# A change to a kernel

A Trainium2 kernel in Tile for eight cores. Each change is traced through the code before it is run; then its result is given, and at the end why.

## The inputs

From the reference program:

~~~python
kernel_name = 'mk_cond_resid_d1_seqx_r2_f8b336'
_drawn_inputs = setup_float32
def setup_float32(seed: int=0):
    np.random.seed(seed)
    _w = jnp.asarray
    def _rec_inputs():
        import jax
        import jax.numpy as jnp
        _rk = jax.random.key(0)
        x = -0.000125 + 0.9999 * jax.random.normal(jax.random.fold_in(_rk, 1), (4, 1024, 1024), jnp.float32)
        _lenS = 1024 - jax.random.randint(jax.random.fold_in(_rk, 7), (4,), 0, max(1, 1024 // 4) + 1, jnp.int32)
        _lenS2 = 1024 - jax.random.randint(jax.random.fold_in(_rk, 8), (4,), 0, max(1, 1024 // 4) + 1, jnp.int32)
        cond_2048 = 7.82532e-05 + 0.0100527 * jax.random.normal(jax.random.fold_in(_rk, 11), (4, 1024), jnp.float32)
        return (x, cond_2048)
    x, cond_2048 = _rec_inputs()
    def _L0_cond_setup():
        import jax, jax.numpy as jnp
        import numpy as np
        NUM_BLOCKS = 8
        NUM_LAYERS = 4
        EPS = 1e-06
        key = jax.random.key(0)
        ks = jax.random.split(key, 6)
        B, S, H = (4, 2048, 1024)
        inputs = jax.random.normal(ks[0], (B, S, H), dtype=jnp.float32)
        query_vectors = jax.random.normal(ks[1], (NUM_LAYERS, H), dtype=jnp.float32) * 0.01
        lim = float(np.sqrt(6.0 / (H + H)))
        Wk = jax.random.uniform(ks[2], (H, H), minval=-lim, maxval=lim, dtype=jnp.float32)
        Wo = jax.random.uniform(ks[3], (H, H), minval=-lim, maxval=lim, dtype=jnp.float32)
        rms_weight = jnp.ones((H,), dtype=jnp.float32)
        ln_gamma = jnp.ones((H,), dtype=jnp.float32)
        ln_beta = jnp.zeros((H,), dtype=jnp.float32)
        return {'inputs': inputs, 'layer_idx': 1, 'rms_weight': rms_weight, 'query_vectors': query_vectors, 'Wk': Wk, 'Wo': Wo, 'ln_gamma': ln_gamma, 'ln_beta': ln_beta}
    _L0_cond_all = _L0_cond_setup()
    _L0_cond_in = {k: v for k, v in _L0_cond_all.items() if k in ('rms_weight', 'Wk', 'Wo', 'ln_gamma', 'ln_beta')}
    del _L0_cond_all
    return {'x': x, 'cond_2048': cond_2048, 'L0_cond_rms_weight': _L0_cond_in['rms_weight'], 'L0_cond_Wk': _L0_cond_in['Wk'], 'L0_cond_Wo': _L0_cond_in['Wo'], 'L0_cond_ln_gamma': _L0_cond_in['ln_gamma'], 'L0_cond_ln_beta': _L0_cond_in['ln_beta']}
def setup_float32(seed=0):
    import zlib
    import numpy as np
    out = dict(_drawn_inputs(seed))
    spreads = {'L0_cond_rms_weight': (1.0, 0.6),
     'L0_cond_ln_gamma': (1.0, 0.2),
     'L0_cond_ln_beta': (0.0, 0.1)}
    factors = {}
    for name, (base, spread) in spreads.items():
        noise = np.random.default_rng([zlib.crc32(name.encode()), seed]).standard_normal(out[name].shape)
        drawn = base * np.exp(spread * noise) if base else spread * noise
        out[name] = jnp.asarray(drawn.astype(out[name].dtype))
    for name, factor in factors.items():
        out[name] = (out[name] * factor).astype(out[name].dtype)
    return out
def setup_inputs():
    return {k: jnp.asarray(v).astype(jnp.bfloat16) for k, v in setup_float32(0).items()}
~~~

## The kernel

This version passes the check below.

~~~python
from concourse import mybir, bass
from concourse.libnrt import ArmIdentity
from concourse.masks import make_identity
from concourse.kernels.custom_comms.operand import get_peer_info
AX8 = ("core_a", "core_b", "hbm")
BF = mybir.dt.bfloat16
F32 = mybir.dt.float32
ACT = mybir.ActivationFunctionType
ALU = mybir.AluOpType
AXL = mybir.AxisListType
POOL = mybir.EngineType.Pool
SP = mybir.EngineType.SP
H = 1024
R8 = 8
CH = 8
def input_shard_spec():
    return {
        "x": (None, AX8, None),
        "cond_2048": (None, AX8),
        "L0_cond_rms_weight": (AX8,),
        "L0_cond_Wk": (AX8, None),
        "L0_cond_Wo": (AX8, None),
    }
def kernel(tc, ins, outs):
    nc = tc.nc
    x, out = ins["x"], outs[0]
    phys = {ArmIdentity(k, n=128).logical: ArmIdentity(k, n=128).pa for k in range(128)}
    groups = [[0], [1], [2, 3]]
    HALF = [slice(0, 512), slice(512, 1024)]
    def send_mask(info):
        mask = info.peer_dma_mask
        return mask
    def after(inst, dep):
        tc.add_manual_dep(
            inst.ins, dep.ins.name,
            mybir.DependencyInfo(mybir.DependencyClass.Sync, mybir.DependencyReason.DATA),
            reason="keep the DMA engines free for the exchange",
        )
    with (
        tc.sbuf_pool(name="sb", bufs=1) as sb,
        tc.tile_pool(name="ps", bufs=1, space=bass.MemoryType.PSUM) as ps,
        tc.tile_pool(name="ps_s", bufs=2, space=bass.MemoryType.PSUM) as ps_s,
        tc.manual_schedule(),
    ):
        xs = [sb.tile([128, H], BF, name=f"x{b}") for b in range(4)]
        wk = [sb.tile([128, 512], BF, name=f"wk{h}") for h in range(2)]
        wo = [sb.tile([128, 512], BF, name=f"wo{h}") for h in range(2)]
        rq = sb.tile([128, 2], BF, name="rq")
        gam = sb.tile([128, H], BF, name="gam")
        grow = sb.tile([1, H], BF, name="grow")
        bet = sb.tile([128, H], BF, name="bet")
        nc.sync.dma_start(out=xs[0][:], in_=x[0])
        for h in range(2):
            nc.sync.dma_start(out=wk[h][:], in_=ins["L0_cond_Wk"][:, HALF[h]])
        nc.sync.dma_start(out=rq[:, 0:1], in_=ins["L0_cond_rms_weight"][:].unsqueeze(1))
        nc.sync.dma_start(out=rq[:, 1:2], in_=ins["cond_2048"][1].unsqueeze(1))
        for h in range(2):
            nc.sync.dma_start(out=wo[h][:], in_=ins["L0_cond_Wo"][:, HALF[h]])
        nc.sync.dma_start(out=grow[:], in_=ins["L0_cond_ln_gamma"][:].unsqueeze(0))
        nc.scalar.preload_act_table_set("natural_log_exp_and_others")
        zero = sb.tile([128, 512], BF, name="zero")
        nc.vector.memset(zero[:], 0.0)
        ones_c = sb.tile([128, 1], BF, name="ones_c")
        nc.vector.memset(ones_c[:], 1.0)
        inv_h = sb.tile([128, 24], BF, name="inv_h")
        nc.vector.memset(inv_h[:], 1.0 / H)
        ones_r = sb.tile([32, 128], BF, name="ones_r")
        nc.vector.memset(ones_r[:], 1.0)
        eps = sb.tile([128, 1], F32, name="eps")
        nc.vector.memset(eps[:], 1e-6)
        ident = sb.tile([128, 128], BF, name="ident")
        make_identity(nc, ident[:])
        ident32 = sb.tile([32, 32], F32, name="ident32")
        make_identity(nc, ident32[:])
        def per_group(name, shape, dt):
            return [sb.tile(shape(len(g)), dt, name=f"{name}{i}") for i, g in enumerate(groups)]
        bl = per_group("bl", lambda nb: [128, nb * CH], BF)
        ball = per_group("ball", lambda nb: [128, R8, nb * CH], BF)
        stl = per_group("stl", lambda nb: [128, 16 * nb], BF)
        stall = per_group("stall", lambda nb: [128, R8, 16 * nb], BF)
        pwl = per_group("pwl", lambda nb: [8 * nb, 128], BF)
        pwall = per_group("pwall", lambda nb: [8 * nb, R8, 128], BF)
        res0 = [sb.tile([128, 512], BF, name=f"res0_{h}") for h in range(2)]
        res = [None] + [sb.tile([128, H], BF, name=f"res{b}") for b in range(1, 4)]
        early = (1, 2, 4, 5, 6)
        rcv = [[None] + [sb.tile([128, H], BF, name=f"rcv{b}_{r}") for r in range(1, 8)] for b in range(4)]
        rch = {r: [sb.tile([128, 512], BF, name=f"rch{r}_{h}") for h in range(2)] for r in early}
        xb = [sb.tile([128, H], BF, name=f"xb{b}") for b in range(4)]
        wkT = [sb.tile([128, 4, 128], BF, name=f"wkT{h}") for h in range(2)]
        woT = [sb.tile([128, 4, 128], BF, name=f"woT{h}") for h in range(2)]
        rwq = sb.tile([128, 1], F32, name="rwq")
        warm = ps.tile([128, 512], F32, name="warm", tag="A0")
        for _ in range(5):
            nc.tensor.matmul(warm[:], zero[:, 0:128], zero[:], start=True, stop=True)
        nc.tensor.matmul(warm[:, 0:128], zero[:, 0:128], zero[:, 0:128], start=True, stop=True)
        shared = [t[:] for t in ball + stall + pwall]
        shared += [t[:] for bb in rcv for t in bb[1:]] + [t[:] for rr in rch.values() for t in rr]
        with tc.collective(replica_groups=[list(range(8))], shared_outs=shared, sems=9 + 1 + 2 + 7 * 4 + 5) as cc:
            sem_b, sem_s, sem_p = cc.sems[0:3], cc.sems[3:6], cc.sems[6:9]
            told = cc.sems[9]
            sent = {8: cc.sems[10], 16: cc.sems[11]}
            it = iter(cc.sems[12:])
            sem_t = [[None] + [next(it) for _ in range(7)] for b in range(4)]
            sem_h = {r: next(it) for r in early}
            def bcast(dst, src, sem):
                cc.remote_dma_broadcast_einops(
                    dst[:], src[:], remote_sem=sem, local_sem=told, repeat="R p f -> S p R f")
                if src is not pwl[-1]:
                    told_inc(src)
                cc.wait_inc(sem, 16, acquire=[dst[:]])
            def told_inc(src, block=False):
                cc.wait_inc(
                    told, nc.gpsimd.remote_dma_broadcast_local_sem_inc, acquire_for_writing=[src[:]],
                    block_collective=block)
            def sums_mm(i, pb, which):
                for k in which:
                    for c in range(CH):
                        nc.tensor.matmul(
                            pb[:, k * CH + c: k * CH + c + 1],
                            xs[groups[i][k]][:, c * 128:(c + 1) * 128], ones_c[:], start=True, stop=True)
            def busy(into, count, width):
                for _ in range(count):
                    nc.tensor.matmul(into[:, 512 - width:512], zero[:, 0:128], zero[:, 0:width], start=True, stop=True)
            def transpose(w, h):
                pt = ps.tile([128, 4, 128], BF, name="pt", tag=f"C{h}")
                for c in range(4):
                    nc.tensor.transpose(pt[:, c, :], w[h][:, c * 128:(c + 1) * 128], ident[:])
                return pt
            def bview(i):
                return ball[i][:].rearrange("p r (b c) -> p c (r b)", c=CH)
            def keys_mm(i):
                pk = ps_s.tile([128, 8 * len(groups[i])], F32, name="pk", tag="sm")
                for c in range(CH):
                    nc.tensor.matmul(pk[:], wkT[c // 4][:, c % 4, :], bview(i)[:, c], start=(c == 0), stop=(c == CH - 1))
                return pk
            def key_stats(i, pk):
                n = 8 * len(groups[i])
                if i == 0:
                    kc = sb.tile([128, n], F32, name="kc")
                    op = nc.vector.tensor_copy(out=kc[:], in_=pk[:])
                    nc.vector.tensor_tensor(out=stl[i][:, 0:n], in0=kc[:], in1=kc[:], op=ALU.mult)
                    nc.vector.tensor_scalar(out=stl[i][:, n:2 * n], in0=kc[:], scalar1=rwq[:, 0:1], scalar2=None, op0=ALU.mult)
                else:
                    nc.scalar.activation(out=stl[i][:, 0:n], in_=pk[:], func=ACT.Square)
                    op = nc.scalar.activation(out=stl[i][:, n:2 * n], in_=pk[:], func=ACT.Copy, scale=rwq[:, 0:1])
                bcast(stall[i], stl[i], sem_s[i])
                return op
            def stats_mm(i, idle=0):
                n = 8 * len(groups[i])
                pst = ps_s.tile([128, 512], F32, name="pst", tag="sm")
                busy(pst, idle, 256)
                for r in range(R8):
                    nc.tensor.matmul(pst[0:n, 0:2 * n], inv_h[:, 0:n], stall[i][:, r], start=(r == 0), stop=(r == R8 - 1))
                return pst[0:n, 0:2 * n]
            def pw_mm(i):
                pp = ps_s.tile([8 * len(groups[i]), 128], F32, name="pp", tag="sm")
                for c in range(CH):
                    nc.tensor.matmul(pp[:], bview(i)[:, c], woT[c // 4][:, c % 4, :], start=(c == 0), stop=(c == CH - 1))
                return pp
            def pw_send(i, pp):
                op = nc.scalar.copy(out=pwl[i][:], in_=pp[:])
                bcast(pwall[i], pwl[i], sem_p[i])
                return op
            class Softmax:
                def __init__(self, i):
                    self.i, self.nb = i, len(groups[i])
                    self.n = n = 8 * self.nb
                    nb = self.nb
                    self.lnv = sb.tile([n, n], F32, name=f"lnv{i}")
                    self.rst = sb.tile([n, n], F32, name=f"rst{i}")
                    self.s = sb.tile([n, 8, nb], F32, name=f"s{i}")
                    self.nm = sb.tile([n, nb], F32, name=f"nm{i}")
                    self.e = sb.tile([n, 8, nb], F32, name=f"e{i}")
                    self.ej = sb.tile([n, 8, nb], F32, name=f"ej{i}")
                    self.es = sb.tile([n, nb], F32, name=f"es{i}")
                    self.ed = sb.tile([n, nb], F32, name=f"ed{i}")
                def rstd(self, pst):
                    self.pst = pst
                    nc.scalar.activation(out=self.lnv[:], in_=pst[:, 0:self.n], func=ACT.Ln, bias=eps[0:self.n, 0:1])
                    nc.scalar.activation(out=self.rst[:], in_=self.lnv[:], func=ACT.Exp, scale=-0.5)
                def score(self):
                    nc.vector.tensor_tensor(
                        out=self.s[:].rearrange("n j b -> n (j b)"), in0=self.pst[:, self.n:2 * self.n], in1=self.rst[:],
                        op=ALU.mult)
                def top(self):
                    nc.vector.tensor_reduce(
                        out=self.nm[:], in_=self.s[:].rearrange("n j b -> n b j"), axis=AXL.X, op=ALU.max, negate=True)
                def exp(self, k=0):
                    nc.scalar.activation(
                        out=self.e[:, :, k], in_=self.s[:, :, k], func=ACT.Exp, bias=self.nm[:, k:k + 1],
                        accum_out=self.es[:, k:k + 1])
                def own(self, k=0):
                    idv = ident32[0:self.n, 0:self.n].rearrange("n (j b) -> n j b", b=self.nb)
                    nc.vector.reciprocal(self.es[:, k:k + 1], self.es[:, k:k + 1])
                    nc.vector.scalar_tensor_tensor(
                        out=self.ej[:, :, k], in0=self.e[:, :, k], scalar=1.0, in1=idv[:, :, k],
                        op0=ALU.mult, op1=ALU.mult, accum_out=self.ed[:, k:k + 1])
                def weights(self, k=0):
                    lh = sb.tile([self.n, 128], BF, name=f"lh{self.i}_{k}")
                    nc.vector.tensor_scalar(
                        out=lh[:], in0=ones_r[0:self.n], scalar1=self.ed[:, k:k + 1], scalar2=self.es[:, k:k + 1],
                        op0=ALU.mult, op1=ALU.mult)
                    return lh
            def y_x(b):
                y = [ps.tile([128, 512], F32, name=f"y{h}", tag=f"{'AC'[b % 2]}{h}") for h in range(2)]
                for h in range(2):
                    nc.tensor.matmul(y[h][:], ident[:], xs[b][:, HALF[h]], start=True, stop=False)
                return y
            def bcast_row(row):
                pg = [ps.tile([128, 512], F32, name=f"pg{h}", tag=f"C{h}") for h in range(2)]
                for h in range(2):
                    nc.tensor.matmul(pg[h][:], ones_r[0:1], row[:, HALF[h]], start=True, stop=True)
                return pg
            def xb_add(b):
                nc.vector.tensor_tensor(out=xb[b][:], in0=xs[b][:], in1=bet[:], op=ALU.add)
            def p_mm(i, y, lh):
                pwf = pwall[i][:].rearrange("n r f -> n (r f)")
                for h in range(2):
                    nc.tensor.matmul(y[h][:], lh[:], pwf[:, HALF[h]], start=False, stop=True)
            class Rows:
                def __init__(self, b, y):
                    self.b, self.y = b, y
                    self.mv = sb.tile([128, 2], F32, name=f"mv{b}")
                    self.rs = sb.tile([128, 1], F32, name=f"rs{b}")
                    self.nmr = sb.tile([128, 1], F32, name=f"nmr{b}")
                    self.z = [sb.tile([128, 512], BF, name=f"z{b}_{h}") for h in range(2)]
                    self.dst = [res0[h][:] if b == 0 else res[b][:, HALF[h]] for h in range(2)]
                def stats(self):
                    bn = sb.tile([128, 2, 6], F32, name=f"bn{self.b}")
                    for h in range(2):
                        nc.vector.bn_stats(out=bn[:, h], in_=self.y[h][:])
                    nc.vector.bn_aggr(out=self.mv[:], in_=bn[:].rearrange("p a b -> p (a b)"))
                def rstd(self):
                    lv = sb.tile([128, 1], F32, name=f"lv{self.b}")
                    nc.scalar.activation(out=lv[:], in_=self.mv[:, 1:2], func=ACT.Ln, bias=eps[:, 0:1])
                    nc.scalar.activation(out=self.rs[:], in_=lv[:], func=ACT.Exp, scale=-0.5)
                def centre(self):
                    nc.vector.scalar_tensor_tensor(
                        out=self.z[0][:], in0=self.y[0][:], scalar=self.mv[:, 0:1], in1=gam[:, HALF[0]],
                        op0=ALU.subtract, op1=ALU.mult)
                def shift(self):
                    nc.vector.tensor_scalar(
                        out=self.nmr[:], in0=self.mv[:, 0:1], scalar1=self.rs[:, 0:1], scalar2=-1.0,
                        op0=ALU.mult, op1=ALU.mult)
                def first(self):
                    nc.vector.scalar_tensor_tensor(
                        out=self.dst[0], in0=self.z[0][:], scalar=self.rs[:, 0:1], in1=xb[self.b][:, HALF[0]],
                        op0=ALU.mult, op1=ALU.add)
                def norm(self):
                    nc.scalar.activation(
                        out=self.z[1][:], in_=self.y[1][:], func=ACT.Identity, scale=self.rs[:, 0:1], bias=self.nmr[:, 0:1])
                def gain(self):
                    nc.vector.tensor_tensor(out=self.z[1][:], in0=self.z[1][:], in1=gam[:, HALF[1]], op=ALU.mult)
                def second(self):
                    nc.vector.tensor_tensor(out=self.dst[1], in0=self.z[1][:], in1=xb[self.b][:, HALF[1]], op=ALU.add)
            def send(b, h=0):
                for arm in tc.SwitchCoreId([POOL], n=128):
                    r = arm.logical % 8
                    base = arm.logical - r
                    if r == 0:
                        for s in range(1, 8):
                            inc = send_mask(get_peer_info(phys[base + s], arm.pa)).bit_count()
                            if b == 0 and s in early:
                                cc.wait_inc(sem_h[s] if h else sem_t[0][s], inc, acquire=[rch[s][h][:]])
                            elif b == 0:
                                cc.wait_inc(sem_t[0][s], inc, acquire=[rcv[0][s][:, HALF[h]]])
                            else:
                                cc.wait_inc(sem_t[b][s], inc, acquire=[rcv[b][s][:]])
                        continue
                    info = get_peer_info(arm.pa, phys[base])
                    if b == 0 and r in early:
                        dst, src, sem = rch[r][h][:], res0[h][:], sem_h[r] if h else sem_t[0][r]
                    elif b == 0:
                        dst, src, sem = rcv[0][r][:, HALF[h]], res0[h][:], sem_t[0][r]
                    else:
                        dst, src, sem = rcv[b][r][:], res[b][:], sem_t[b][r]
                    mask = send_mask(info)
                    cc.remote_dma(
                        dst, src, remote_sem=sem, local_sem=sent[mask.bit_count()], pid=info.peer_pid,
                        routing_id=info.peer_routing_id, dma_engine_mask=mask)
                    cc.wait_inc(
                        sent[mask.bit_count()], mask.bit_count(), acquire_for_writing=[src], block_collective=b == 3)
            pb0 = ps_s.tile([128, CH], F32, name="pb", tag="sm")
            sums_mm(0, pb0, [0])
            busy(warm, 1, 128)
            bl0 = nc.vector.tensor_copy(out=bl[0][:], in_=pb0[:])
            bcast(ball[0], bl[0], sem_b[0])
            after(nc.sync.dma_start(out=xs[1][:], in_=x[1]), bl0)
            pt = transpose(wk, 0)
            nc.vector.tensor_copy(out=wkT[0][:], in_=pt[:])
            pt = ps.tile([128, 2, 128], BF, name="pt", tag="C1")
            for c in range(2):
                nc.tensor.transpose(pt[:, c, :], wk[1][:, c * 128:(c + 1) * 128], ident[:])
            nc.scalar.copy(out=wkT[1][:, 0:2], in_=pt[:])
            pt = ps.tile([128, 2, 128], BF, name="pt", tag="B0")
            for c in range(2):
                nc.tensor.transpose(pt[:, c, :], wk[1][:, (c + 2) * 128:(c + 3) * 128], ident[:])
            nc.vector.tensor_copy(out=wkT[1][:, 2:4], in_=pt[:])
            busy(warm, 2, 128)
            nc.vector.scalar_tensor_tensor(
                out=rwq[:], in0=rq[:, 0:1], scalar=float(H), in1=rq[:, 1:2], op0=ALU.mult, op1=ALU.mult)
            pk = keys_mm(0)
            pt0 = transpose(wo, 0)
            pt1 = transpose(wo, 1)
            kq = key_stats(0, pk)
            after(nc.sync.dma_start(out=bet[:], in_=ins["L0_cond_ln_beta"][:].partition_broadcast(128)), kq)
            nc.scalar.copy(out=woT[0][:], in_=pt0[:])
            nc.vector.tensor_copy(out=woT[1][:], in_=pt1[:])
            sm = [Softmax(i) for i in range(3)]
            y = y_x(0)
            pp = pw_mm(0)
            pst = stats_mm(0)
            pwc = pw_send(0, pp)
            for b in (2, 3):
                after(nc.sync.dma_start(out=xs[b][:], in_=x[b]), pwc)
            pb = ps_s.tile([128, CH], F32, name="pb", tag="sm")
            sums_mm(1, pb, [0])
            nc.vector.tensor_copy(out=bl[1][:], in_=pb[:])
            bcast(ball[1], bl[1], sem_b[1])
            pg = bcast_row(grow)
            idle = ps.tile([128, 512], F32, name="idle", tag="B1")
            busy(idle, 1, 384)
            sm[0].rstd(pst)
            sm[0].score()
            sm[0].top()
            sm[0].exp()
            nc.scalar.copy(out=gam[:, HALF[0]], in_=pg[0][:])
            sm[0].own()
            lh = sm[0].weights()
            pk = keys_mm(1)
            busy(idle, 1, 384)
            key_stats(1, pk)
            nc.scalar.copy(out=gam[:, HALF[1]], in_=pg[1][:])
            p_mm(0, y, lh)
            xb_add(0)
            rows = Rows(0, y)
            rows.stats()
            y = y_x(1)
            pst = stats_mm(1)
            pp = pw_mm(1)
            sm[1].rstd(pst)
            rows.rstd()
            pb = ps_s.tile([128, 2 * CH], F32, name="pb", tag="sm")
            sums_mm(2, pb, [0, 1])
            busy(idle, 2, 512)
            pw_send(1, pp)
            nc.scalar.copy(out=bl[2][:], in_=pb[:])
            bcast(ball[2], bl[2], sem_b[2])
            rows.centre()
            sm[1].score()
            rows.shift()
            rows.norm()
            rows.first()
            send(0, 0)
            sm[1].top()
            sm[1].exp()
            rows.gain()
            sm[1].own()
            rows.second()
            lh = sm[1].weights()
            pk = keys_mm(2)
            pp = pw_mm(2)
            p_mm(1, y, lh)
            key_stats(2, pk)
            pw_send(2, pp)
            send(0, 1)
            xb_add(1)
            pst = stats_mm(2)
            y_next = y_x(2)
            sm[2].rstd(pst)
            for b in range(1, 4):
                rows = Rows(b, y)
                rows.stats()
                rows.rstd()
                if b == 1:
                    sm[2].score()
                rows.centre()
                if b == 1:
                    sm[2].top()
                rows.shift()
                rows.norm()
                rows.first()
                if b == 1:
                    sm[2].exp(0)
                    sm[2].exp(1)
                rows.gain()
                if b < 3:
                    y = y_next
                    sm[2].own(b - 1)
                rows.second()
                if b == 3:
                    told_inc(pwl[-1], block=True)
                send(b)
                if b < 3:
                    p_mm(2, y, sm[2].weights(b - 1))
                    xb_add(b + 1)
                    if b == 1:
                        y_next = y_x(3)
        def store(b, r, src, cols=slice(0, H)):
            nc.sync.dma_start(out=out[b, r * 128:(r + 1) * 128, cols], in_=src[:])
        def halves(r):
            return res0 if r == 0 else rch[r]
        order = (1, 2, 4, 5, 6, 3, 7)
        stores = [(0, r, halves(r)[0], HALF[0]) for r in (0, 1, 2, 4)]
        stores += [(0, r, halves(r)[h], HALF[h]) for r, h in ((0, 1), (5, 0), (6, 0))]
        stores += [(0, r, halves(r)[1], HALF[1]) for r in (1, 2, 4, 5, 6)]
        stores += [(0, r, rcv[0][r]) for r in (3, 7)]
        stores += [(b, r, rcv[b][r] if r else res[b]) for b in range(1, 4) for r in (0,) + order]
        for part in (stores[:-4], stores[-4:]):
            for arm in tc.SwitchCoreId([SP], n=128):
                if arm.logical % 8 == 0:
                    for each in part:
                        store(*each)
            if part[-1] is not stores[-1]:
                nc.sync.keepalive_nop([nc.sync.lower_ap(t[:]) for t in ball + stall + pwall + [src for b, r, src, *_ in part if r]])
~~~

## The check

Each version is built for the chip and then run in the instruction-level simulator with its race detector on. The run must end, and the outputs must be finite and agree with the reference within bounds. A version can fail by a data race, a semaphore race, a deadlock, NaN or inf, wrong values, a read of memory that it has not written, or a refusal by the build. The simulator fills memory that was never written with NaN and refuses most reads of bytes that still belong to an earlier tile. Tile gives a tile its slot at its first write; tiles of one tag take their slots in the order in which the code first writes them, while other ready work may be reordered; a deadlock over slots is found when the kernel is built.

## Change 1, to the kernel above

~~~diff
--- before.py
+++ after.py
@@ -16,8 +16,6 @@
 def input_shard_spec():
     return {
         "x": (None, AX8, None),
-        "cond_2048": (None, AX8),
-        "L0_cond_rms_weight": (AX8,),
         "L0_cond_Wk": (AX8, None),
         "L0_cond_Wo": (AX8, None),
     }
@@ -45,17 +43,18 @@
         xs = [sb.tile([128, H], BF, name=f"x{b}") for b in range(4)]
         wk = [sb.tile([128, 512], BF, name=f"wk{h}") for h in range(2)]
         wo = [sb.tile([128, 512], BF, name=f"wo{h}") for h in range(2)]
-        rq = sb.tile([128, 2], BF, name="rq")
+        rq = sb.tile([8, 2, 128], BF, name="rq")
         gam = sb.tile([128, H], BF, name="gam")
         grow = sb.tile([1, H], BF, name="grow")
-        bet = sb.tile([128, H], BF, name="bet")
+        brow = sb.tile([1, H], BF, name="brow")
         nc.sync.dma_start(out=xs[0][:], in_=x[0])
         for h in range(2):
             nc.sync.dma_start(out=wk[h][:], in_=ins["L0_cond_Wk"][:, HALF[h]])
-        nc.sync.dma_start(out=rq[:, 0:1], in_=ins["L0_cond_rms_weight"][:].unsqueeze(1))
-        nc.sync.dma_start(out=rq[:, 1:2], in_=ins["cond_2048"][1].unsqueeze(1))
+        nc.sync.dma_start(out=rq[:, 0], in_=ins["L0_cond_rms_weight"][:].rearrange("(r p) -> r p", p=128))
+        nc.sync.dma_start(out=rq[:, 1], in_=ins["cond_2048"][1].rearrange("(r p) -> r p", p=128))
         for h in range(2):
             nc.sync.dma_start(out=wo[h][:], in_=ins["L0_cond_Wo"][:, HALF[h]])
+        nc.sync.dma_start(out=brow[:], in_=ins["L0_cond_ln_beta"][:].unsqueeze(0))
         nc.sync.dma_start(out=grow[:], in_=ins["L0_cond_ln_gamma"][:].unsqueeze(0))
         nc.scalar.preload_act_table_set("natural_log_exp_and_others")
         zero = sb.tile([128, 512], BF, name="zero")
@@ -83,18 +82,28 @@
         res0 = [sb.tile([128, 512], BF, name=f"res0_{h}") for h in range(2)]
         res = [None] + [sb.tile([128, H], BF, name=f"res{b}") for b in range(1, 4)]
         early = (1, 2, 4, 5, 6)
+        pairs = {(5, 0), (1, 1), (5, 1)}
         rcv = [[None] + [sb.tile([128, H], BF, name=f"rcv{b}_{r}") for r in range(1, 8)] for b in range(4)]
-        rch = {r: [sb.tile([128, 512], BF, name=f"rch{r}_{h}") for h in range(2)] for r in early}
+        rch = {}
+        for h in range(2):
+            for r in early:
+                if (r, h) in pairs:
+                    rcp = sb.tile([128, 2, 512], BF, name=f"rcp{r}_{h}")
+                    rch[r, h], rch[r + 1, h] = rcp[:, 0], rcp[:, 1]
+                    rch[r, h, "pair"] = rcp[:]
+                elif (r, h) not in rch:
+                    rch[r, h] = sb.tile([128, 512], BF, name=f"rch{r}_{h}")[:]
         xb = [sb.tile([128, H], BF, name=f"xb{b}") for b in range(4)]
         wkT = [sb.tile([128, 4, 128], BF, name=f"wkT{h}") for h in range(2)]
         woT = [sb.tile([128, 4, 128], BF, name=f"woT{h}") for h in range(2)]
-        rwq = sb.tile([128, 1], F32, name="rwq")
+        rwq = sb.tile([8, 128], F32, name="rwq")
+        rwqT = sb.tile([128, 8, 16], BF, name="rwqT")
         warm = ps.tile([128, 512], F32, name="warm", tag="A0")
         for _ in range(5):
             nc.tensor.matmul(warm[:], zero[:, 0:128], zero[:], start=True, stop=True)
         nc.tensor.matmul(warm[:, 0:128], zero[:, 0:128], zero[:, 0:128], start=True, stop=True)
         shared = [t[:] for t in ball + stall + pwall]
-        shared += [t[:] for bb in rcv for t in bb[1:]] + [t[:] for rr in rch.values() for t in rr]
+        shared += [t[:] for bb in rcv for t in bb[1:]] + [t for k, t in rch.items() if len(k) == 3 or (k not in pairs and (k[0] - 1, k[1]) not in pairs)]
         with tc.collective(replica_groups=[list(range(8))], shared_outs=shared, sems=9 + 1 + 2 + 7 * 4 + 5) as cc:
             sem_b, sem_s, sem_p = cc.sems[0:3], cc.sems[3:6], cc.sems[6:9]
             told = cc.sems[9]
@@ -136,22 +145,24 @@
             def key_stats(i, pk):
                 n = 8 * len(groups[i])
                 if i == 0:
-                    kc = sb.tile([128, n], F32, name="kc")
-                    op = nc.vector.tensor_copy(out=kc[:], in_=pk[:])
-                    nc.vector.tensor_tensor(out=stl[i][:, 0:n], in0=kc[:], in1=kc[:], op=ALU.mult)
-                    nc.vector.tensor_scalar(out=stl[i][:, n:2 * n], in0=kc[:], scalar1=rwq[:, 0:1], scalar2=None, op0=ALU.mult)
+                    op = nc.vector.tensor_copy(out=stl[i][:, n:2 * n], in_=pk[:])
+                    nc.vector.tensor_tensor(
+                        out=stl[i][:, 0:n], in0=stl[i][:, n:2 * n], in1=stl[i][:, n:2 * n], op=ALU.mult)
                 else:
                     nc.scalar.activation(out=stl[i][:, 0:n], in_=pk[:], func=ACT.Square)
-                    op = nc.scalar.activation(out=stl[i][:, n:2 * n], in_=pk[:], func=ACT.Copy, scale=rwq[:, 0:1])
+                    op = nc.scalar.copy(out=stl[i][:, n:2 * n], in_=pk[:])
                 bcast(stall[i], stl[i], sem_s[i])
                 return op
-            def stats_mm(i, idle=0):
+            def stats_mm(i):
                 n = 8 * len(groups[i])
-                pst = ps_s.tile([128, 512], F32, name="pst", tag="sm")
-                busy(pst, idle, 256)
+                psq = ps_s.tile([128, 512], F32, name="psq", tag="sm")
+                pdot = ps.tile([128, 512], F32, name="pdot", tag="B0")
                 for r in range(R8):
-                    nc.tensor.matmul(pst[0:n, 0:2 * n], inv_h[:, 0:n], stall[i][:, r], start=(r == 0), stop=(r == R8 - 1))
-                return pst[0:n, 0:2 * n]
+                    nc.tensor.matmul(psq[0:n, 0:n], inv_h[:, 0:n], stall[i][:, r, 0:n], start=(r == 0), stop=(r == R8 - 1))
+                for r in range(R8):
+                    nc.tensor.matmul(
+                        pdot[0:n, 0:n], rwqT[:, r, 0:n], stall[i][:, r, n:2 * n], start=(r == 0), stop=(r == R8 - 1))
+                return psq[0:n, 0:n], pdot[0:n, 0:n]
             def pw_mm(i):
                 pp = ps_s.tile([8 * len(groups[i]), 128], F32, name="pp", tag="sm")
                 for c in range(CH):
@@ -176,11 +187,11 @@
                     self.ed = sb.tile([n, nb], F32, name=f"ed{i}")
                 def rstd(self, pst):
                     self.pst = pst
-                    nc.scalar.activation(out=self.lnv[:], in_=pst[:, 0:self.n], func=ACT.Ln, bias=eps[0:self.n, 0:1])
+                    nc.scalar.activation(out=self.lnv[:], in_=pst[0], func=ACT.Ln, bias=eps[0:self.n, 0:1])
                     nc.scalar.activation(out=self.rst[:], in_=self.lnv[:], func=ACT.Exp, scale=-0.5)
                 def score(self):
                     nc.vector.tensor_tensor(
-                        out=self.s[:].rearrange("n j b -> n (j b)"), in0=self.pst[:, self.n:2 * self.n], in1=self.rst[:],
+                        out=self.s[:].rearrange("n j b -> n (j b)"), in0=self.pst[1], in1=self.rst[:],
                         op=ALU.mult)
                 def top(self):
                     nc.vector.tensor_reduce(
@@ -211,8 +222,18 @@
                 for h in range(2):
                     nc.tensor.matmul(pg[h][:], ones_r[0:1], row[:, HALF[h]], start=True, stop=True)
                 return pg
-            def xb_add(b):
-                nc.vector.tensor_tensor(out=xb[b][:], in0=xs[b][:], in1=bet[:], op=ALU.add)
+            def xb_mm(b, tags):
+                pxb = [(ps_s if tags[h] == "sm" else ps).tile([128, 512], F32, name=f"pxb{h}", tag=tags[h]) for h in range(2)]
+                for h in range(2):
+                    nc.tensor.matmul(pxb[h][:], ident[:], xs[b][:, HALF[h]], start=True, stop=False)
+                    nc.tensor.matmul(pxb[h][:], ones_r[0:1], brow[:, HALF[h]], start=False, stop=True)
+                return pxb
+            def xb_copy(b, pxb):
+                for h in range(2):
+                    if b == 0:
+                        nc.vector.tensor_copy(out=xb[b][:, HALF[h]], in_=pxb[h][:])
+                    else:
+                        nc.scalar.copy(out=xb[b][:, HALF[h]], in_=pxb[h][:])
             def p_mm(i, y, lh):
                 pwf = pwall[i][:].rearrange("n r f -> n (r f)")
                 for h in range(2):
@@ -246,13 +267,13 @@
                     nc.vector.scalar_tensor_tensor(
                         out=self.dst[0], in0=self.z[0][:], scalar=self.rs[:, 0:1], in1=xb[self.b][:, HALF[0]],
                         op0=ALU.mult, op1=ALU.add)
-                def norm(self):
+                def norm(self, h=1):
                     nc.scalar.activation(
-                        out=self.z[1][:], in_=self.y[1][:], func=ACT.Identity, scale=self.rs[:, 0:1], bias=self.nmr[:, 0:1])
-                def gain(self):
-                    nc.vector.tensor_tensor(out=self.z[1][:], in0=self.z[1][:], in1=gam[:, HALF[1]], op=ALU.mult)
-                def second(self):
-                    nc.vector.tensor_tensor(out=self.dst[1], in0=self.z[1][:], in1=xb[self.b][:, HALF[1]], op=ALU.add)
+                        out=self.z[h][:], in_=self.y[h][:], func=ACT.Identity, scale=self.rs[:, 0:1], bias=self.nmr[:, 0:1])
+                def gain(self, h=1):
+                    nc.vector.tensor_tensor(out=self.z[h][:], in0=self.z[h][:], in1=gam[:, HALF[h]], op=ALU.mult)
+                def second(self, h=1):
+                    nc.vector.tensor_tensor(out=self.dst[h], in0=self.z[h][:], in1=xb[self.b][:, HALF[h]], op=ALU.add)
             def send(b, h=0):
                 for arm in tc.SwitchCoreId([POOL], n=128):
                     r = arm.logical % 8
@@ -261,7 +282,7 @@
                         for s in range(1, 8):
                             inc = send_mask(get_peer_info(phys[base + s], arm.pa)).bit_count()
                             if b == 0 and s in early:
-                                cc.wait_inc(sem_h[s] if h else sem_t[0][s], inc, acquire=[rch[s][h][:]])
+                                cc.wait_inc(sem_h[s] if h else sem_t[0][s], inc, acquire=[rch[s, h]])
                             elif b == 0:
                                 cc.wait_inc(sem_t[0][s], inc, acquire=[rcv[0][s][:, HALF[h]]])
                             else:
@@ -269,7 +290,7 @@
                         continue
                     info = get_peer_info(arm.pa, phys[base])
                     if b == 0 and r in early:
-                        dst, src, sem = rch[r][h][:], res0[h][:], sem_h[r] if h else sem_t[0][r]
+                        dst, src, sem = rch[r, h], res0[h][:], sem_h[r] if h else sem_t[0][r]
                     elif b == 0:
                         dst, src, sem = rcv[0][r][:, HALF[h]], res0[h][:], sem_t[0][r]
                     else:
@@ -297,19 +318,22 @@
                 nc.tensor.transpose(pt[:, c, :], wk[1][:, (c + 2) * 128:(c + 3) * 128], ident[:])
             nc.vector.tensor_copy(out=wkT[1][:, 2:4], in_=pt[:])
             busy(warm, 2, 128)
-            nc.vector.scalar_tensor_tensor(
-                out=rwq[:], in0=rq[:, 0:1], scalar=float(H), in1=rq[:, 1:2], op0=ALU.mult, op1=ALU.mult)
             pk = keys_mm(0)
             pt0 = transpose(wo, 0)
             pt1 = transpose(wo, 1)
-            kq = key_stats(0, pk)
-            after(nc.sync.dma_start(out=bet[:], in_=ins["L0_cond_ln_beta"][:].partition_broadcast(128)), kq)
+            key_stats(0, pk)
+            nc.vector.tensor_tensor(out=rwq[:], in0=rq[:, 0], in1=rq[:, 1], op=ALU.mult)
+            prw = ps.tile([128, 8], F32, name="prw", tag="B0")
+            nc.tensor.matmul(prw[:], rwq[:], ident32[0:8, 0:8], start=True, stop=True)
             nc.scalar.copy(out=woT[0][:], in_=pt0[:])
             nc.vector.tensor_copy(out=woT[1][:], in_=pt1[:])
+            nc.vector.tensor_copy(out=rwqT[:], in_=prw[:].unsqueeze(2).to_broadcast([128, 8, 16]))
             sm = [Softmax(i) for i in range(3)]
             y = y_x(0)
             pp = pw_mm(0)
             pst = stats_mm(0)
+            pxb = xb_mm(0, ("B1", "C0"))
+            xb_copy(0, pxb)
             pwc = pw_send(0, pp)
             for b in (2, 3):
                 after(nc.sync.dma_start(out=xs[b][:], in_=x[b]), pwc)
@@ -332,7 +356,6 @@
             key_stats(1, pk)
             nc.scalar.copy(out=gam[:, HALF[1]], in_=pg[1][:])
             p_mm(0, y, lh)
-            xb_add(0)
             rows = Rows(0, y)
             rows.stats()
             y = y_x(1)
@@ -344,14 +367,14 @@
             sums_mm(2, pb, [0, 1])
             busy(idle, 2, 512)
             pw_send(1, pp)
-            nc.scalar.copy(out=bl[2][:], in_=pb[:])
-            bcast(ball[2], bl[2], sem_b[2])
             rows.centre()
             sm[1].score()
             rows.shift()
             rows.norm()
             rows.first()
+            nc.scalar.copy(out=bl[2][:], in_=pb[:])
             send(0, 0)
+            bcast(ball[2], bl[2], sem_b[2])
             sm[1].top()
             sm[1].exp()
             rows.gain()
@@ -364,52 +387,59 @@
             key_stats(2, pk)
             pw_send(2, pp)
             send(0, 1)
-            xb_add(1)
             pst = stats_mm(2)
             y_next = y_x(2)
+            pxb = xb_mm(1, ("B1", "sm"))
             sm[2].rstd(pst)
+            xb_copy(1, pxb)
             for b in range(1, 4):
                 rows = Rows(b, y)
                 rows.stats()
                 rows.rstd()
+                rows.shift()
+                for h in range(2):
+                    rows.norm(h)
                 if b == 1:
                     sm[2].score()
-                rows.centre()
-                if b == 1:
                     sm[2].top()
-                rows.shift()
-                rows.norm()
-                rows.first()
-                if b == 1:
                     sm[2].exp(0)
                     sm[2].exp(1)
-                rows.gain()
+                if b < 3:
+                    pxb = xb_mm(b + 1, ("B1", "B0"))
+                    xb_copy(b + 1, pxb)
+                rows.gain(0)
+                rows.second(0)
                 if b < 3:
                     y = y_next
                     sm[2].own(b - 1)
-                rows.second()
+                rows.gain(1)
+                rows.second(1)
                 if b == 3:
                     told_inc(pwl[-1], block=True)
                 send(b)
                 if b < 3:
                     p_mm(2, y, sm[2].weights(b - 1))
-                    xb_add(b + 1)
                     if b == 1:
                         y_next = y_x(3)
-        def store(b, r, src, cols=slice(0, H)):
-            nc.sync.dma_start(out=out[b, r * 128:(r + 1) * 128, cols], in_=src[:])
-        def halves(r):
-            return res0 if r == 0 else rch[r]
+        def store(dst, src):
+            nc.sync.dma_start(out=dst, in_=src)
+        def rows_of(b, r, cols=slice(0, H), n=1):
+            dst = out[b, r * 128:(r + n) * 128, cols]
+            return dst if n == 1 else dst.rearrange("(n p) c -> p n c", n=n)
         order = (1, 2, 4, 5, 6, 3, 7)
-        stores = [(0, r, halves(r)[0], HALF[0]) for r in (0, 1, 2, 4)]
-        stores += [(0, r, halves(r)[h], HALF[h]) for r, h in ((0, 1), (5, 0), (6, 0))]
-        stores += [(0, r, halves(r)[1], HALF[1]) for r in (1, 2, 4, 5, 6)]
-        stores += [(0, r, rcv[0][r]) for r in (3, 7)]
-        stores += [(b, r, rcv[b][r] if r else res[b]) for b in range(1, 4) for r in (0,) + order]
+        stores = [(rows_of(0, 0, HALF[0]), res0[0][:])]
+        stores += [(rows_of(0, r, HALF[0]), rch[r, 0]) for r in (1, 2, 4)]
+        stores += [(rows_of(0, 0, HALF[1]), res0[1][:])]
+        stores += [(rows_of(0, 5, HALF[0], 2), rch[5, 0, "pair"])]
+        stores += [(rows_of(0, 1, HALF[1], 2), rch[1, 1, "pair"])]
+        stores += [(rows_of(0, 4, HALF[1]), rch[4, 1])]
+        stores += [(rows_of(0, 5, HALF[1], 2), rch[5, 1, "pair"])]
+        stores += [(rows_of(0, r), rcv[0][r][:]) for r in (3, 7)]
+        stores += [(rows_of(b, r), (rcv[b][r] if r else res[b])[:]) for b in range(1, 4) for r in (0,) + order]
         for part in (stores[:-4], stores[-4:]):
             for arm in tc.SwitchCoreId([SP], n=128):
                 if arm.logical % 8 == 0:
                     for each in part:
                         store(*each)
             if part[-1] is not stores[-1]:
-                nc.sync.keepalive_nop([nc.sync.lower_ap(t[:]) for t in ball + stall + pwall + [src for b, r, src, *_ in part if r]])
+                nc.sync.keepalive_nop([nc.sync.lower_ap(t) for t in [t[:] for t in ball + stall + pwall] + [src for _, src in part]])
~~~

### Trace

1. The hunks in order.
 - Shard spec: `cond_2048` and `rms_weight` become whole on every core.
 - Loads: `rq` becomes [8,2,128], `brow` [1,1024] replaces `bet`, and two DMAs are reshaped.
 - Receive buffers: `rch` is a dict keyed (r,h), with pair tiles `rcp` [128,2,512]. `rwq` becomes [8,128], `rwqT` [128,8,16] is new, and `shared` is rebuilt.
 - `key_stats` sends unscaled keys. `stats_mm` returns two PSUM tiles: `psq` (tag sm) and `pdot` (tag B0).
 - `Softmax` reads `pst[0]` and `pst[1]`.
 - `xb_add` becomes `xb_mm`/`xb_copy`, with tags B1, C0, sm and B0.
 - `norm`, `gain` and `second` take h; `send` uses the new keys.
 - Main order: `prw` on B0 is added, the bl[2] copy and its broadcast move, and the loop body is reordered.
 - Stores are rewritten with paired rows, and the keepalive list changes.

2. `rq`. `rearrange("(r p) -> r p", p=128)` on 1024 elements gives [8,128], the shape of `rq[:, 0]`; row 1 of cond also has 1024 elements because it is no longer sharded. Both halves are written before `rwq` reads them.

3. `rwqT`. The matmul takes lhsT `rwq` [8,128] F32 and rhs `ident32[0:8,0:8]` F32, giving [128,8] in `prw`: entry (p,r) is rms·cond at index 128r+p. Both operands are fp32, start at partition 0 and lie in SBUF, and 8 columns fit a bank. The copy broadcasts each value over 16 columns, so all of [128,8,16] is written. Group sizes give n = 8, 8, 16, so `rwqT[:, r, 0:n]` stays inside.

4. Is the dot product still the same number? Formerly keys were scaled by H·rms·cond locally and summed with 1/H. Now `rwqT[:, r]` times `stall[i][:, r, n:2n]` is summed over r and p, and the H factor is gone from both sides. The new form needs slot r to hold shard r. `p_mm` reads `pwall` as `n (r f)` in column order, which requires the same correspondence, so the indexing is consistent. Every output row carries the dot for all n columns, as before. Rounding moves from the scaled product to the key and the weight separately, each in bf16, which is comparable in size.

5. `key_stats(0)` writes the keys to `stl[:, n:2n]`, then squares from that slice into `stl[:, 0:n]`. The slices are disjoint and the same-engine read is ordered by Tile. All 16·nb columns are written before `bcast`.

6. PSUM space: tags A0, A1, B0, B1, C0, C1 are six banks, and sm has two. That is eight, exactly the total; no new tag is added, and [128,512] F32 is 2 KiB, one bank.

7. Can B0 deadlock? First writes are pt (wk), prw, pdot0, pdot1, pdot2, pxb1 for b=2, then for b=3. Their last readers are the wkT copy, the rwqT copy, sm[0].score, sm[1].score, sm[2].score and xb_copy(2). Each reader is written before the next tile's first write: `stats_mm(1)` follows sm[0].score, `stats_mm(2)` follows sm[1].score, and in trip b=1 score precedes `xb_mm(2, ...)`. The `rwqT` copy needs only `prw`, already issued on PE, so PE waiting in `stats_mm(0)` cannot block it.

8. B1: pt no longer appears there; pxb0(0), idle, pxb0(1), pxb0(2), pxb0(3). `idle` has its last write at `busy(idle, 2, 512)`, before `xb_mm(1)`. C0: wk pt, pt0, pxb1(0), pg0, y(1), y(3). pt0 is freed by the woT[0] copy, pxb1(0) by DVE `xb_copy(0)`, pg0 by the gam copy, y(1) by the reads of trip 1, before `y_x(3)` is written.

9. sm, two slots: pb0, pk0, pp0, psq0, pb1, pk1, psq1, pp1, pb2, pk2, pp2, psq2, pxb1(1). Is the moved bl[2] copy a hazard? pp2 needs pb2 freed by that ACT copy, now after `rows.norm()` and before `pw_mm(2)`. Its predecessors on ACT (pw_send(1), norm) need pp1 and `nmr`, which do not depend on pp2. pxb1(1) needs pp2, freed by `pw_send(2)`, written earlier. No loop appears.

10. Broadcast of ball[2] after `send(0, 0)`. The sends depend on groups 0 and 1 only, both already broadcast; core 0's waits need the other cores' sends, which need nothing of ball[2]. `told` is still incremented and waited in the same broadcast order, and the last unpaired one is still closed by `told_inc(pwl[-1], block=True)`.

11. `xb_mm`: identity times x with start=True, stop=False, then `ones_r[0:1]` [1,128] by `brow` [1,512] with start=False. Both cover the same bank and all 128 partitions, so the second adds to set bits. The Trainium skill's PSUM page states that a matmul without first_mm accumulates where the bit is set. The two halves use separate banks.

12. Does each xb arrive before its use? xb[0] is copied before `rows.first()`; xb[1] before the loop; xb[2] in trip 1 before trip 2; xb[3] in trip 2 before trip 3. Trip 3 issues no `xb_mm`.

13. Rows for b≥1: `shift` follows `stats` and `rstd`, both norms write z[0] and z[1] from y, then gain and second. This gives (y−mean)·rs·gam + xb, the old value. y[h] is read by DVE in bn_stats and then by ACT in norm; norm needs rs, which needs mv, so the two engines do not share the bank at once. `psq` (ACT) and `pdot` (DVE) are in separate banks. Each DVE two-input operation has at most one PSUM input.

14. `rch`: h=0 makes singles 1, 2, 4 and pair 5/6; h=1 makes pairs 1/2 and 5/6 and single 4. The shared filter keeps the three pair views and four singles, seven tiles covering all ten keys. A destination `rcp[:, 1]` is a slice of a shared tile, like `rcv[0][r][:, HALF[h]]`. Two senders write disjoint halves under different semaphores, and each wait acquires its own half.

15. Stores: `out[0, 640:896, 0:512]` rearranged as p n c is [128,2,512], equal to the pair tile. Half 0 covers 0,1,2,4,5,6; half 1 covers 0,1,2,4,5,6; rows 3 and 7 are whole. No block is missing or doubled. A pair store overlaps both acquired halves, so it must follow both.

16. The keepalive list now also names res0 and res, all written on every core before `send`. It keeps every received buffer of the first part.

17. SBUF: `bet` (2 KiB) goes, `brow` reserves 2 KiB, and `rq`, `rwq` and `rwqT` add about 1.2 KiB. Growth is small.

18. No fault was found. The riskiest access is `rwqT[:, r, 0:n]` against `stall[i][:, r, n:2 * n]`, which now depends on slot order; it is closed by `pwall[i][:].rearrange("n r f -> n (r f)")`, which needs that same order. The B0 chain is the second risk and closes through the score lines. The internals of `to_broadcast` and the collective are unseen. The forecast is a pass.

Verdict before the run: it passes the check (chance of passing: 84 in 100).

### Result

The version passed the check.

## Why change 1 passed

A near version deadlocked:

~~~text
concourse.bass_interp.DeadlockException: Deadlock detected!
Tile pxb1_1208 (needed by I-1211, InstMatmult from kernel.py::228) is waiting for a slot of tag 'B0' of pool 'ps' (bufs=1); all of that tag's slots are held by pdot_1190.
If the tiles on a line above must be live at the same time, raise bufs= for their tag or give some of them another tag.
Core 0, ins I-1212, InstMatmult from kernel.py::229 deadlocked waiting for instruction I-1211, InstMatmult from kernel.py::228 to start in instruction I-1212
Core 0, ins I-1215, InstMatmult from kernel.py::218 deadlocked waiting for instruction I-1212, InstMatmult from kernel.py::229 to start in instruction I-1215
[cut]
~~~

From that version to this one:

~~~diff
--- before.py
+++ after.py
@@ -224,5 +224,5 @@
                 return pg
             def xb_mm(b, tags):
-                pxb = [ps.tile([128, 512], F32, name=f"pxb{h}", tag=tags[h]) for h in range(2)]
+                pxb = [(ps_s if tags[h] == "sm" else ps).tile([128, 512], F32, name=f"pxb{h}", tag=tags[h]) for h in range(2)]
                 for h in range(2):
                     nc.tensor.matmul(pxb[h][:], ident[:], xs[b][:, HALF[h]], start=True, stop=False)
@@ -389,6 +389,6 @@
             send(0, 1)
             pst = stats_mm(2)
-            pxb = xb_mm(1, ("B1", "B0"))
             y_next = y_x(2)
+            pxb = xb_mm(1, ("B1", "sm"))
             sm[2].rstd(pst)
             xb_copy(1, pxb)
~~~

The easiest place to break is tag B0, which has one slot. `pdot` of `stats_mm(2)` holds it until `sm[2].score()`, and in trip b=1 that DVE read follows `rows.shift()`. `shift` needs `rows.rstd()`, which is queued on ScalarE behind `xb_copy(1, pxb)`.

The near version called `xb_mm(1, ("B1", "B0"))`. Its message says `pxb1_1208`, needed by I-1211, waits for B0, held by `pdot_1190`. That closes a cycle: the matmul waits for score, score for shift, shift for rstd, rstd for the copy, and the copy for the matmul. The message names the tile pair; the rest of the cycle is read from the code, so likely. I-1212 and I-1215 only queue behind it on TensorE.

Here `xb_mm(1, ("B1", "sm"))` puts `pxb1` in the two-slot tag, drawn from `ps_s`. The move of `y_next = y_x(2)` ahead of it changes only the TensorE order; no link of the cycle runs through it. The slot it takes was last held by `pp` of `pw_mm(2)`, freed by the copy in `pw_send(2, pp)`, which is issued earlier and needs neither score nor `xb_copy(1)`. The next B0 tile is `pxb1` of `xb_mm(b + 1, ("B1", "B0"))` in trip 1, written after score.

The deciding rule, from the message and the check, is that a tile's first write waits until its tag's slot is free. The simulator pass says nothing about a chip.

The trace in hindsight. The forecast was right, and steps 7 and 9 decided it: B0's next tile follows score, and `pxb1(1)` takes the slot that `pw_send(2)` frees. Step 7 did not walk the chain copy, rstd, shift, score that the near run closes.

Step 7, "needs only `prw`": on the in-order VectorE queue the `rwqT` copy also sits behind the `woT[1]` copy, which waits for `pt1`.

Step 8, "`pt` no longer appears there": it never did. In the earlier kernel B1 held only `idle`; `pt` used C0, C1 and B0.

Step 10, "core 0's waits": a default `cc.wait_inc` executes nothing; later uses of the acquired buffers wait.

The result settles, for the simulator and within the check's bounds, step 4's slot order and step 18's doubt about `to_broadcast`.

To carry over. When a new PSUM tile joins a one-slot tag, check that the current holder's last read does not wait, through any engine's queue order, on work that needs the new tile; here the path ran from TensorE through `xb_copy` and `rows.rstd()` on ScalarE to `rows.shift()` and score on VectorE.
